# A change to a kernel

A Trainium2 kernel in raw Bass. Each change is traced through the code before it is run; then its result is given, and at the end why.

## The kernel

This version passes the check below. Parts that the changes do not touch are left out, as marked.

~~~python
class Chain:
    def __init__(self, engine, done):
        self.engine, self.done, self.count = engine, done, 0
    def step(self, instruction):
        self.count += 1
        instruction.then_inc(self.done, 1)
        self.engine.wait_ge(self.done, self.count)
def vit_tower(nc, A, out, stop):
    import concourse.bass as bass
    from concourse import mybir
    from contextlib import ExitStack
    F32, BF16, I32, U32 = mybir.dt.float32, mybir.dt.bfloat16, mybir.dt.int32, mybir.dt.uint32
    ALU, ACT, AX = mybir.AluOpType, mybir.ActivationFunctionType, mybir.AxisListType
    ts, ds = bass.ts, bass.ds
    P = 128
    IMAGES, S, D = 64, 51, 64
    T = IMAGES * S
    TILES = (T + P - 1) // P
    TP = TILES * P
    BANK = 512
    PATCH_COLS, STRIDE_COLS, PATCH_ROWS, NH, NW = 25, 12, 64, 3, 17
    GROUP = 8
    GCOLS = GROUP * S
    GROUPS = IMAGES // GROUP
    CHUNKS = [(c, min(BANK, TP - c)) for c in range(0, TP, BANK)]
    EDGES = A["L0_ffn_edge_index"].shape[1]
    EC = EDGES // P
    LN_EPS = 1e-5
    top = ExitStack()
    sb = lambda name, shape, dt=F32, ctx=top: ctx.enter_context(nc.sbuf_tensor(name, shape, dt))
    stage_semaphores, serial = [], [0]
    def sem(name, ctx=top):
        if ctx is top:
            return ctx.enter_context(nc.semaphore(name))
        serial[0] += 1
        stage_semaphores.append(nc.alloc_semaphore("%s_%d" % (name, serial[0])))
        return stage_semaphores[-1]
    psum = top.enter_context(nc.psum_tensor("psum", [P, 8 * BANK], F32))
    def bank(k, n=1):
        return psum[:, k * BANK:(k + n) * BANK]
    tok = sb("tok", [P, TILES, D])
    feat = sb("feat", [P, TP])
    ident = sb("ident", [P, P])
    ones_col = sb("ones_col", [P, 1])
    table = nc.dram_tensor("node_table", (TP, 20), F32, kind="Internal").ap()
    W, loads = {}, {}
# ... lines 47 to 58 stand in the diff
    def bias64(part, name, n, src):
        W[name] = take(n)
        loads.setdefault(part, []).append((W[name][D:D + 1], src))
    def row(ap):
        return ap.rearrange("(a n) -> a n", a=1)
    def column(ap):
        return ap.rearrange("(n a) -> n a", a=1)
    def spread(ap, n):
        return ap.rearrange("(a n) -> a n", a=1).broadcast_to([n, ap.shape[0]])
    tw = A["L0_tok_weight"].rearrange("(r c) o -> r c o", c=PATCH_COLS)
    W["tok"] = sb("w_tok", [P, 13, D])
# ... lines 70 to 82 left out
    for n in ("att_src", "att_dst", "b_gat", "ln_gamma", "ln_beta"):
        weight("gat", n, [P, 16], spread(A["L0_ffn_" + n], P))
    W["f0w1"] = take(4 * P).rearrange("p (e h) -> p e h", h=P)
    loads["ffn0"] = [(W["f0w1"][0:D], A["L0_ffn_W1"].rearrange("e d h -> d e h"))]
# ... lines 87 to 137 stand in the diff
                engine.dma_start(tile if isinstance(tile, bass.AP) else tile[:], src).then_inc(loaded[part], 16)
    def wait_weights(engine, part):
        engine.wait_ge(loaded[part], 16 * len(loads[part]))
    def ap(x):
        return x if isinstance(x, bass.AP) else x[:]
    SORTS = 2
    SC = EC // SORTS
    SLOTS = 8
# ... lines 146 to 154 stand in the diff
    def tokens_and_keys():
# ... lines 156 to 196 stand in the diff
            pool.wait_ge(consts_done, 1)
            nc.gpsimd.memset(ones_col[:], 1.0).then_inc(consts_done, 1)
            pool.wait_ge(consts_done, 2)
            nc.gpsimd.memset(feat[0:D, T:TP], 0.0).then_inc(consts_done, 1)
            pool.wait_ge(consts_done, 3)
            chain.step(nc.gpsimd.memset(ident[:], 0.0))
            nc.gpsimd.affine_select(out=ident[:], in_=ident[:], compare_op=ALU.not_equal, fill=1.0, base=0,
                                    pattern=[[-1, P]], channel_multiplier=1).then_inc(consts_done, 1)
            pool.wait_ge(counted, 1)
# ... lines 206 to 241 stand in the diff
            chain.step(nc.vector.tensor_reduce(count[:, 0:1], eights[:], AX.X, ALU.add))
            chain.step(nc.vector.tensor_scalar(trips[:], count[:, 0:1], float(DEPTH - 1), None, ALU.add))
            chain.step(nc.vector.tensor_scalar(trips[:], trips[:], 2, None, ALU.arith_shift_right))
            base = 0
            for c in range(SORTS):
                part = key[:, c * SC:(c + 1) * SC]
                n_eights = dve.value_load(eights[0:1, c:c + 1], min_val=1, max_val=SC // 8)
                with dve.Fori(0, n_eights) as i:
                    nc.vector.max(top8[:], part).then_inc(sort_done[c], 1)
                    dve.wait_ge(sort_done[c], i * 2 + 1)
                    nc.vector.memset(spare[:, 0:1], 0.0)
                    nc.vector.tensor_copy(order[:, ds((base + i) * 8, 8)], top8[:])
                    nc.vector.match_replace(part, top8[:], part, -1.0).then_inc(sort_done[c], 1)
# ... lines 255 to 260 stand in the diff
            chain.step(nc.vector.tensor_scalar(field[:], as_int[:], 12, 127, ALU.arith_shift_right, ALU.bitwise_and))
# ... lines 262 to 268 stand in the diff
        mean = sb(name + "mean", [P, TILES], F32, ctx)
        var = sb(name + "var", [P, TILES], F32, ctx)
# ... lines 271 to 275 left out
        block = ctx.enter_context(nc.Block())
# ... lines 277 to 279 left out
        def _(dve):
            chain = Chain(dve, dve_done)
            nc.vector.memset(eps[:], LN_EPS)
            chain.step(nc.vector.tensor_reduce(mean[:], z3, AX.X, ALU.add))
            chain.step(nc.vector.tensor_scalar(mean[:], mean[:], 1.0 / D, None, ALU.mult))
            chain.step(nc.vector.tensor_tensor(tok[:], z3, wide(mean), ALU.subtract))
            chain.step(nc.vector.tensor_tensor(squares[:], tok[:], tok[:], ALU.mult))
            nc.vector.tensor_reduce(var[:], squares[:], AX.X, ALU.add).then_inc(var_done, 1)
            dve.wait_ge(std_done, 1)
            chain.step(nc.vector.reciprocal(mean[:], var[:]))
            nc.vector.tensor_tensor(tok[:], tok[:], wide(mean), ALU.mult).then_inc(tok_done, 1)
        @block.scalar
        def _(act):
            act.wait_ge(var_done, 1)
            nc.scalar.activation(var[:], var[:], ACT.Sqrt, bias=eps[:, 0:1], scale=1.0 / D).then_inc(std_done, 1)
            for c, (start, n) in enumerate(CHUNKS):
                act.wait_ge(turned, c + 1)
                nc.scalar.copy(feat[0:D, start:start + n], bank(c)[0:D, 0:n]).then_inc(copied, 1)
        @block.tensor
        def _(pe):
            pe.wait_ge(tok_done, 1)
            for c, (start, n) in enumerate(CHUNKS):
                for j in range(n // P):
                    mm = nc.tensor.transpose(bank(c)[0:D, j * P:(j + 1) * P], tok[:, start // P + j, :], ident[:])
                mm.then_inc(turned, 1)
# ... lines 305 to 313 left out
    def attention0():
        ctx = ExitStack()
        local = lambda name, shape, dt=F32: sb(name, shape, dt, ctx)
        mark = lambda name: sem(name, ctx)
# ... lines 318 to 322 left out
        high, total = local("high", [S, 2, GROUP]), local("total", [S, 2, GROUP])
        mixT = local("mixT", [D + 1, TP])
        proj_done, proj_copied, v_done, v_copied, m_done = (mark(n) for n in ("proj_done", "proj_copied", "v_done", "v_copied", "m_done"))
# ... lines 326 to 331 stand in the diff
        @block.tensor
        def _(pe):
            wait_weights(pe, "attn0")
# ... lines 335 to 342 left out
            pe.wait_ge(mixT_set, 6)
# ... lines 344 to 382 left out
            pe.wait_ge(mix_copied, GROUPS)
            pe.wait_ge(mixT_set, 6)
            close_block(pe, z, lambda t: [(mixT[:, t * P:(t + 1) * P], W["a0o"][:])]).then_inc(z_done, 1)
        @block.scalar
        def _(act):
            wait_weights(act, "attn0")
# ... lines 389 to 395 left out
            act.wait_ge(mixT_set, 6)
            for g in range(GROUPS):
                act.wait_ge(exp_in, g + 1)
                nc.scalar.activation(prob[:, g % 2], prob[:, g % 2], ACT.Exp, scale=D ** -0.5).then_inc(exp_done, 1)
                act.wait_ge(pT_done, g + 1)
                nc.scalar.copy(probT[0:S, g % 2].rearrange("p a b -> p (a b)"), bank(5)[0:S, 0:GCOLS]).then_inc(pT_copied, 1)
                act.wait_ge(mix_done, g + 1)
                nc.scalar.copy(mixT[0:D, g * GCOLS:(g + 1) * GCOLS], bank(6 + g % 2)[0:D, 0:GCOLS]).then_inc(mix_copied, 1)
        @block.gpsimd
        def _(pool):
            nc.gpsimd.memset(qT[D:P, :], 0.0).then_inc(mixT_set, 1)
            nc.gpsimd.memset(kT[D:P, :], 0.0).then_inc(mixT_set, 1)
            pool.wait_ge(mixT_set, 2)
            nc.gpsimd.memset(v[:], 0.0).then_inc(mixT_set, 1)
            nc.gpsimd.memset(probT[:], 0.0).then_inc(mixT_set, 1)
            pool.wait_ge(mixT_set, 4)
# ... lines 412 to 417 stand in the diff
            wait_weights(dve, "attn0")
            dve.wait_ge(mixT_set, 6)
            for g in range(GROUPS):
# ... lines 421 to 430 left out
            for g in range(GROUPS):
# ... lines 432 to 437 left out
                ins = nc.vector.tensor_tensor(prob[:, g % 2], s3, wide(high), ALU.subtract)
                ins.then_inc(exp_in, 1)
# ... lines 440 to 449 left out
    def per(x, n):
        return x.rearrange("p (t a) -> p t a", a=1).broadcast_to([P, TILES, n])
# ... lines 452 to 462 left out
    def top_two(chain, name, ctx, scores, E, exp_wanted, exp_given):
# ... lines 464 to 468 left out
        nc.vector.tensor_tensor(m2[:], m2[:], m1[:], ALU.subtract).then_inc(exp_wanted, 1)
# ... lines 470 to 478 left out
    HEADS, FIELDS = 4, 20
    def graph_gates():
        ctx = ExitStack()
        local = lambda name, shape, dt=F32: sb(name, shape, dt, ctx)
        mark = lambda name: sem(name, ctx)
        nodes = local("nodes", [P, TILES, FIELDS])
        a_dst = local("a_dst", [P, TILES, HEADS])
        dst_parts = local("dst_parts", [P, 3, TILES * HEADS], BF16)
        rest = local("rest", [P, TILES * HEADS])
# ... lines 488 to 493 stand in the diff
            mark1(n) for n in ("h_done", "nodes_ready", "table_ready", "high_ready", "high_known", "dve_done1"))
        block = inner.enter_context(nc.Block())
        @block.tensor
        def _(pe):
            wait_weights(pe, "gat")
# ... lines 499 to 504 stand in the diff
            chain = Chain(dve, dve_done1)
# ... lines 506 to 511 stand in the diff
                chain.step(nc.vector.tensor_tensor(work[:], nodes[:, :, 0:16], att, ALU.mult))
                ins = nc.vector.tensor_reduce(dst, work[:].rearrange("p t (h k) -> p t h k", k=4), AX.X, ALU.add)
                chain.step(ins)
# ... lines 515 to 523 left out
        def _(pool):
            nc.gpsimd.iota(lane_index[:], [[1, P]], base=0, channel_multiplier=0,
                           allow_small_or_imprecise_dtypes=True).then_inc(high_known, 1)
            pool.wait_ge(nodes_ready, 1)
            nc.gpsimd.partition_all_reduce(high_all[:], high[:], P, bass.bass_isa.ReduceOp.max).then_inc(high_known, 1)
            pool.wait_ge(high_known, 2)
        @block.sync
        def _(sp):
# ... lines 532 to 537 stand in the diff
        mark2 = lambda name: sem(name, inner)
        ring = lambda name, n, shape, dt=F32: [local2("%s%d" % (name, q), shape, dt) for q in range(n)]
        idx = ring("idx", DEPTH, [P, SLOTS], U32)
        got = ring("got", DEPTH, [P, SLOTS, FIELDS])
# ... lines 542 to 556 left out
        block = inner.enter_context(nc.Block())
# ... lines 558 to 560 left out
        def _(pool):
            n = n_trips(pool)
            with pool.Fori(0, n) as i:
                for q in range(DEPTH):
# ... lines 565 to 567 left out
                    nc.gpsimd.tensor_copy(idx[q][:], edge_src[:, ds(i * (DEPTH * SLOTS) + SLOTS * q, SLOTS)]).then_inc(idx_ready, 1)
# ... lines 569 to 632 left out
        def _(dve):
            dve.sem_inc(got_free, DEPTH)
            STEPS = 4
            def masks(q, col):
# ... lines 637 to 640 left out
                nc.vector.tensor_tensor(is_hi[q % DEPTH][:], lanes(TILES), slots(edge_dhi, TILES), ALU.is_equal).then_inc(hot_ready, 1)
# ... lines 642 to 644 left out
            with dve.Fori(0, n) as i:
                for q in range(DEPTH):
                    g1 = i * DEPTH + (q + 1)
                    def step(ins, k):
                        ins.then_inc(dve_done2, 1)
                        dve.wait_ge(dve_done2, i * (DEPTH * STEPS) + (q * STEPS + k))
# ... lines 651 to 664 left out
                    nc.vector.tensor_tensor(logit[:, 0], logit[:, 0], logit[:, 1], ALU.subtract).then_inc(exp_wanted, 1)
# ... lines 666 to 678 left out
        inner.close()
        inner = ExitStack()
# ... lines 681 to 687 stand in the diff
        dve_done3, own_wanted, own_given, std_wanted, std_given, pair_wanted, pair_given = (mark3(n) for n in (
            "dve_done3", "own_wanted", "own_given", "std_wanted", "std_given", "pair_wanted", "pair_given"))
        block = inner.enter_context(nc.Block())
        shared = {}
        @block.vector
        def _(dve):
# ... lines 694 to 708 stand in the diff
            chain.step(nc.vector.tensor_scalar(own[:, 0], sums[:, :, 16:20], 1e-16, None, ALU.add))
            chain.step(nc.vector.reciprocal(own[:, 0], own[:, 0]))
            chain.step(nc.vector.tensor_tensor(grouped(mixed[:]), grouped(sums[:, :, 0:16]), each4(own[:, 0]), ALU.mult))
# ... lines 712 to 717 left out
            nc.vector.tensor_reduce(var[:], work[:], AX.X, ALU.add).then_inc(std_wanted, 1)
# ... lines 719 to 725 left out
            gap, finish = top_two(chain, "g0", inner, scores[:], 4, pair_wanted, pair_given)
            shared["gap"] = gap
            chain.step(finish())
# ... lines 729 to 735 stand in the diff
            nc.scalar.activation(shared["gap"][:], shared["gap"][:], ACT.Exp).then_inc(pair_given, 1)
        inner.close()
        ctx.close()
    def experts(name, part, E, HC, w1, b1, w2, b2, z):
        ctx = ExitStack()
        mark = lambda n: sem(name + n, ctx)
        hidden = sb(name + "hidden", [P, 2, E * HC, BANK], F32, ctx)
        weighed = sb(name + "weighed", [P, 2, E, D], F32, ctx)
        h_done, gelu_done, y_done, y_read, z_part, dve_done = (
            mark(n) for n in ("h_done", "gelu_done", "y_done", "y_read", "z_part", "dve_done"))
        block = ctx.enter_context(nc.Block())
        M = E * HC
        @block.tensor
        def _(pe):
            wait_weights(pe, part)
            done_tiles = 0
            def up(c):
                start, n = CHUNKS[c]
                for m in range(M):
                    k = c * M + m
                    if k >= 4:
                        pe.wait_ge(gelu_done, k - 3)
                    nc.tensor.matmul(bank(k % 4)[:, 0:n], w1[:, m, :], feat[:, start:start + n],
                                     start=True, stop=True).then_inc(h_done, 1)
            def down(c):
                start, n = CHUNKS[c]
                pe.wait_ge(gelu_done, (c + 1) * M)
# ... lines 763 to 779 left out
        def _(act):
            wait_weights(act, part)
            for c, (start, n) in enumerate(CHUNKS):
                if c >= 2:
                    act.wait_ge(y_done, CHUNKS[c - 1][0] // P)
                for m in range(M):
                    k = c * M + m
                    act.wait_ge(h_done, k + 1)
                    nc.scalar.activation(hidden[:, c % 2, m, 0:n], bank(k % 4)[:, 0:n], ACT.Gelu,
                                         bias=b1[:, m:m + 1]).then_inc(gelu_done, 1)
# ... lines 790 to 809 left out
    def recurrent1():
        ctx = ExitStack()
        local = lambda name, shape, dt=F32: sb(name, shape, dt, ctx)
        mark = lambda name: sem(name, ctx)
# ... lines 814 to 832 left out
        block = ctx.enter_context(nc.Block())
        @block.gpsimd
        def _(pool):
            nc.gpsimd.iota(step_no[:], [[1, S]], base=0, channel_multiplier=0,
                           allow_small_or_imprecise_dtypes=True).then_inc(pool_done, 1)
            nc.gpsimd.memset(x_re[:, T:TP], 0.0).then_inc(x_set, 1)
            nc.gpsimd.memset(x_im[:, T:TP], 0.0).then_inc(x_set, 1)
        @block.tensor
        def _(pe):
# ... lines 842 to 851 left out
            for t in range(TILES):
                cols = slice(t * P, (t + 1) * P)
                nc.tensor.matmul(z[:, t * D:(t + 1) * D], x_re[:, cols], W["C_re"][:], start=True, stop=False)
# ... lines 855 to 858 left out
        def _(act):
            wait_weights(act, "attn1")
            nc.scalar.activation(decay[:], W["nu"][:], ACT.Exp).then_inc(exps, 1)
            nc.scalar.activation(gamma[:], W["gamma_log"][:], ACT.Exp).then_inc(exps, 1)
            act.wait_ge(exps, 2)
            nc.scalar.activation(decay[:], decay[:], ACT.Exp, scale=-1.0).then_inc(exps, 1)
            act.wait_ge(angles_ready, 1)
            nc.scalar.activation(wave[:], angle[:], ACT.Sin).then_inc(sines, 1)
        @block.vector
        def _(dve):
# ... lines 869 to 871 left out
            chain.step(nc.vector.tensor_scalar(angle[:, 1], step_no[:], W["theta"][:, 0:1], None, ALU.mult))
# ... lines 873 to 881 left out
            nc.vector.tensor_scalar(c_minus[:], W["C_im"][:], -1.0, None, ALU.mult)
            chain.step(nc.vector.tensor_scalar(keep[0:D], ident[0:D, 0:D], W["D"][:, 0:1], None, ALU.mult))
# ... lines 884 to 892 left out
            for g in range(GROUPS):
# ... lines 894 to 898 left out
                ins = nc.vector.tensor_tensor(u4[:, 3], re, over_group(wave_in, 1), ALU.mult)
# ... lines 900 to 910 left out
                cols = slice(g * GCOLS, (g + 1) * GCOLS)
# ... lines 912 to 916 left out
    def single_expert1():
        ctx = ExitStack()
        local = lambda name, shape, dt=F32: sb(name, shape, dt, ctx)
        mark = lambda name: sem(name, ctx)
# ... lines 921 to 929 left out
        (h_done, gelu_done, g_done, exp_wanted, exp_given, y_done, y_read, z_part, dve_done) = (mark1(n) for n in (
            "h_done", "gelu_done", "g_done", "exp_wanted", "exp_given", "y_done", "y_read", "z_part", "dve_done"))
        block = inner.enter_context(nc.Block())
        @block.tensor
        def _(pe):
# ... lines 935 to 940 left out
                    nc.tensor.matmul(bank(k % 4)[:, 0:n], W["f1w1"][:, c * P:(c + 1) * P], feat[:, start:start + n],
                                     start=True, stop=True).then_inc(h_done, 1)
                    k += 1
            pe.wait_ge(gelu_done, k)
            for t in range(TILES):
                cols = slice(t * P, (t + 1) * P)
                g = bank(6)[:, t * E:(t + 1) * E]
                nc.tensor.matmul(g, hidden[:, 0, cols], W["f1wg"][:, 0], start=True, stop=False)
                nc.tensor.matmul(g, hidden[:, 1, cols], W["f1wg"][:, 1], start=False, stop=False)
                mm = nc.tensor.matmul(g, feat[:, cols], W["f1bg"], start=False, stop=True)
            mm.then_inc(g_done, 1)
            for t in range(TILES):
                cols = slice(t * P, (t + 1) * P)
# ... lines 954 to 957 left out
                    nc.tensor.matmul(y, hidden[:, c, cols], W["f1wd"][:, c].rearrange("p e d -> p (e d)"),
                                     start=(c == 0), stop=False)
                nc.tensor.matmul(y, feat[:, cols], W["f1bd"], start=False, stop=True).then_inc(y_done, 1)
        @block.scalar
        def _(act):
            wait_weights(act, "ffn1")
            k = 0
            for start, n in CHUNKS:
                for c in range(2):
                    act.wait_ge(h_done, k + 1)
                    nc.scalar.activation(hidden[:, c, start:start + n], bank(k % 4)[:, 0:n], ACT.Gelu,
                                         bias=W["f1b1"][:, c:c + 1]).then_inc(gelu_done, 1)
                    k += 1
            act.wait_ge(exp_wanted, 1)
            nc.scalar.activation(score[:], score[:], ACT.Exp).then_inc(exp_given, 1)
# ... lines 973 to 998 left out
    def regrouped2():
        ctx = ExitStack()
        local = lambda name, shape, dt=F32: sb(name, shape, dt, ctx)
        mark = lambda name: sem(name, ctx)
        H, HD, R = 8, 8, IMAGES
# ... lines 1004 to 1006 left out
        qkv = qkv_all[0:R]
# ... lines 1008 to 1015 left out
        mixed = local("mixed2", [S, D, R])
# ... lines 1017 to 1027 left out
        block = ctx.enter_context(nc.Block())
        @block.gpsimd
        def _(pool):
            nc.gpsimd.memset(qkv_all[R:P, 0:2], 0.0).then_inc(pad_set, 1)
            nc.gpsimd.memset(mixT[D:P, :], 0.0).then_inc(pad_set, 1)
            pool.wait_ge(pad_set, 2)
            nc.gpsimd.memset(mixT[0:D, T:TP], 0.0).then_inc(pad_set, 1)
# ... lines 1035 to 1108 left out
        def _(dve):
            chain = Chain(dve, dve_done)
            wait_weights(dve, "attn2")
            for pair in range(PAIRS):
                n = min(2, S - 2 * pair)
                dve.wait_ge(p_done, pair + 1)
                for j in range(n):
                    c = 2 * pair + j
                    ins = nc.vector.tensor_tensor(
# ... lines 1118 to 1127 left out
            nc.vector.tensor_copy(q_wide[:], q_top[:].rearrange("p (c a) -> p c a", a=1).broadcast_to([QUARTER, 4, R])).then_inc(qw_done, 1)
# ... lines 1129 to 1131 left out
            nc.vector.tensor_tensor(q3, q3, wide, ALU.subtract).then_inc(q_wanted, 1)
# ... lines 1133 to 1137 left out
            nc.vector.tensor_reduce(q_sum[:], q3, AX.X, ALU.add).then_inc(qs_ready, 1)
# ... lines 1139 to 1146 left out
    def routed2():
        ctx = ExitStack()
        local = lambda name, shape, dt=F32: sb(name, shape, dt, ctx)
        mark = lambda name: sem(name, ctx)
# ... lines 1151 to 1159 left out
        block = ctx.enter_context(nc.Block())
        @block.gpsimd
        def _(pool):
            nc.gpsimd.memset(h2[:, T:TP], 0.0).then_inc(pad_set, 1)
        @block.vector
        def _(dve):
            chain = Chain(dve, dve_done)
            wait_weights(dve, "ffn2")
            for l in range(2):
# ... lines 1169 to 1171 left out
                chain.step(nc.vector.tensor_tensor(ww[:, l, :, 0:P], ww[:, l, :, 0:P], eye, ALU.add))
                chain.step(nc.vector.tensor_scalar(ww[:, l, :, P], W["f2br"][:, l], W["f2bs"][:, l:l + 1], None, ALU.add))
# ... lines 1174 to 1180 stand in the diff
                        ins = nc.vector.tensor_copy(mine[q][l][:], ww[:, l, ds(e, 1), :].rearrange("p a o -> p (a o)"))
                    ins.then_inc(staged, 1)
        @block.tensor
        def _(pe):
            wait_weights(pe, "ffn2")
# ... lines 1186 to 1188 left out
                nc.tensor.matmul(bank(c % 2)[:, 0:n], W["f2wi"][:], feat[:, start:start + n],
                                 start=True, stop=True).then_inc(in_done, 1)
# ... lines 1191 to 1200 left out
            pe.wait_ge(two_read, IMAGES + 2)
            pe.wait_ge(pad_set, 1)
            close_block(pe, z, lambda t: [(h2[:, t * P:(t + 1) * P], W["f2wo"][:])], W["f2bo"][:]).then_inc(z_done, 1)
        @block.scalar
        def _(act):
            wait_weights(act, "ffn2")
            for c, (start, n) in enumerate(CHUNKS):
                act.wait_ge(in_done, c + 1)
                nc.scalar.activation(h0[:, start:start + n], bank(c % 2)[:, 0:n], ACT.Relu,
                                     bias=W["f2bi"][:, 0:1]).then_inc(in_read, 1)
# ... lines 1211 to 1222 left out
    def heads3():
        ctx = ExitStack()
        local = lambda name, shape, dt=F32: sb(name, shape, dt, ctx)
        mark = lambda name: sem(name, ctx)
        H, HALF = 8, 64
# ... lines 1228 to 1230 left out
        values = [local("values%d" % q, [P, 2, H // 2 * D]) for q in range(2)]
# ... lines 1232 to 1243 left out
        block = ctx.enter_context(nc.Block())
        @block.gpsimd
        def _(pool):
            for q in range(2):
                nc.gpsimd.memset(x[q][:], 0.0).then_inc(ready, 1)
                nc.gpsimd.memset(prob[q][:], 0.0).then_inc(ready, 1)
            pool.wait_ge(ready, 4)
            for half in (keys[0], keys[1], wkq, wvo, mixT):
                nc.gpsimd.memset(half[D:P], 0.0).then_inc(ready, 1)
            pool.wait_ge(ready, 9)
            nc.gpsimd.memset(mixT[0:D, T:TP], 0.0).then_inc(ready, 1)
# ... lines 1255 to 1258 left out
                nc.tensor.matmul(bank(0)[0:D, h * D:(h + 1) * D], W["a3k"][:, h], W["a3q"][:, h], start=True, stop=True)
                mm = nc.tensor.matmul(bank(1)[0:D, (h % 2 * 4 + h // 2) * D:(h % 2 * 4 + h // 2 + 1) * D], W["a3k"][:, h],
                                      W["a3o"][:, h], start=True, stop=True)
# ... lines 1262 to 1357 left out
                def step(ins, k):
                    ins.then_inc(dve_done, 1)
                    dve.wait_ge(dve_done, steps_before + k)
# ... lines 1361 to 1394 left out
        block = inner.enter_context(nc.Block())
        @block.tensor
        def _(pe):
            wait_weights(pe, "ffn3")
            for t in range(TILES):
                g = bank(6)[:, t * 8:(t + 1) * 8]
                mm = nc.tensor.matmul(g, feat[:, t * P:(t + 1) * P], W["f3wg"], start=True, stop=True)
            mm.then_inc(g_done, 1)
        @block.vector
        def _(dve):
            chain = Chain(dve, dve_done)
            dve.wait_ge(g_done, 1)
            chain.step(nc.vector.tensor_copy(score[:], bank(6)[:, 0:TILES * 8].rearrange("p (t e) -> p t e", e=8)))
            gap, finish = top_two(chain, "g3", inner, score[:], 8, exp_wanted, exp_given)
            shared["gap"] = gap
            chain.step(finish())
        @block.scalar
        def _(act):
            act.wait_ge(exp_wanted, 1)
            nc.scalar.activation(shared["gap"][:], shared["gap"][:], ACT.Exp).then_inc(exp_given, 1)
# ... lines 1415 to 1426 left out
    written = sem("written")
    block = ctx.enter_context(nc.Block())
    @block.sync
    def _(sp):
        rows_out = out.rearrange("b s d -> (b s) d")
        whole = T // P
        sp.dma_start(rows_out[0:whole * P].rearrange("(t p) d -> p t d", p=P), tok[:, 0:whole, :]).then_inc(written, 16)
        sp.dma_start(rows_out[whole * P:T], tok[0:T - whole * P, whole, :]).then_inc(written, 16)
        for part in loads:
            wait_weights(sp, part)
        sp.wait_ge(written, 32)
# ... lines 1438 to 1441 left out
    A = {k: np.asarray(v) for k, v in inputs.items() if k not in ("L3_attn_wv",)}
    for n in ("L0_attn_Wq", "L0_attn_Wk", "L0_attn_Wv", "L0_attn_Wo", "L2_attn_Wq", "L2_attn_Wk", "L2_attn_Wv",
              "L2_ffn_Wi", "L2_ffn_Wo", "L0_ffn_b1"):
        A[n] = A[n].T
    for n in ("L0_ffn_att_src", "L0_ffn_att_dst"):
        A[n] = A[n].reshape(16)
# ... lines 1448 to 1456 left out
def kernel(**inputs):
# ... lines 1458 to 1464 left out
           for k, a in arrays.items()}
    out = nc.dram_tensor("out", (64, 51, 64), mybir.dt.float32, kind="ExternalOutput").ap()
    vit_tower(nc, aps, out, STOP)
    r = run(nc, [{"in_" + k: a for k, a in arrays.items()}], core_ids=[0])
    return r.results[0]["out"]
STOP = 8
~~~

## The check

Each version is built for the chip and then run in the instruction-level simulator with its race detector on. The run must end, and the outputs must be finite and agree with the reference within bounds. A version can fail by a data race, a semaphore race, a deadlock, NaN or inf, wrong values, a read of memory that it has not written, or a refusal by the build. The simulator fills memory that was never written with NaN and refuses most reads of bytes that still belong to an earlier tile.

## Change 1, to the kernel above

~~~diff
--- before.py
+++ after.py
@@ -47,12 +47,13 @@
     def weight(part, name, shape, src):
         W[name] = sb("w_" + name, shape)
         loads.setdefault(part, []).append((W[name], src))
-    padded = sb("padded", [P, 5200])
+    padded = {"layer 0": sb("padded0", [P, 976])}
     padded_end = [0]
     def take(n):
         padded_end[0] += n
-        assert padded_end[0] <= padded.shape[1]
-        return padded[:, padded_end[0] - n:padded_end[0]]
+        tile = list(padded.values())[-1]
+        assert padded_end[0] <= tile.shape[1]
+        return tile[:, padded_end[0] - n:padded_end[0]]
     def weight64(part, name, n, src):
         W[name] = take(n)
         loads.setdefault(part, []).append((W[name][0:D], src))
@@ -87,51 +88,56 @@
     weight("ffn0", "f0b1", [P, 4], A["L0_ffn_b1"])
     weight("ffn0", "f0w2", [P, 4, D], A["L0_ffn_W2"].rearrange("e h d -> h e d"))
     bias64("ffn0", "f0b2", 4 * D, A["L0_ffn_b2"].rearrange("(a e) d -> a (e d)", a=1))
-    for n in ("B_re", "B_im"):
-        weight64("attn1", n, P, A["L1_attn_" + n])
-    for n in ("C_re", "C_im"):
-        weight("attn1", n, [P, D], A["L1_attn_" + n])
-    weight("attn1", "D", [D, 1], column(A["L1_attn_D"]))
-    for n in ("nu", "theta", "gamma_log"):
-        weight("attn1", n, [P, 1], column(A["L1_attn_" + n]))
-    weight64("ffn1", "f1w1", 256, A["L1_ffn_W1"])
-    weight("ffn1", "f1b1", [P, 2], A["L1_ffn_b1"])
-    weight("ffn1", "f1wg", [P, 2, 8], A["L1_ffn_Wg"].rearrange("(c p) e -> p c e", p=P))
-    bias64("ffn1", "f1bg", 8, row(A["L1_ffn_bg"]))
-    W["f1wd"] = sb("w_f1wd", [P, 2, 8, D])
-    for c in range(2):
-        loads["ffn1"].append((W["f1wd"][:, c], A["L1_ffn_Wd"][:, c * P:(c + 1) * P, :].rearrange("e p d -> p e d")))
-    bias64("ffn1", "f1bd", 8 * D, A["L1_ffn_bd"].rearrange("(a e) d -> a (e d)", a=1))
-    W["a2"] = take(3 * D).rearrange("p (i d) -> p i d", i=3)
-    W["a2b"] = sb("w_a2b", [D, 3, D])
-    loads["attn2"] = []
-    for i, n in enumerate("qkv"):
-        loads["attn2"] += [(W["a2"][0:D, i], A["L2_attn_W" + n]), (W["a2b"][:, i], spread(A["L2_attn_b" + n], D))]
-    weight64("ffn2", "f2wi", P, A["L2_ffn_Wi"])
-    weight("ffn2", "f2bi", [P, 1], column(A["L2_ffn_bi"]))
-    W["f2w"] = sb("w_f2w", [P, 2, 16, P + 1])
-    weight("ffn2", "f2ws", [P, 2, P], A["L2_ffn_Ws"].rearrange("l i o -> i l o"))
-    weight("ffn2", "f2bs", [P, 2], A["L2_ffn_bs"])
-    weight("ffn2", "f2br", [P, 2, 16], A["L2_ffn_br"])
-    weight("ffn2", "f2wo", [P, D], A["L2_ffn_Wo"])
-    bias64("ffn2", "f2bo", D, row(A["L2_ffn_bo"]))
-    for layer in range(2):
-        loads["ffn2"].append((W["f2w"][:, layer, :, 0:P], A["L2_ffn_Wr"][layer].rearrange("e i o -> i e o")))
-    route = sb("route", [1, IMAGES], I32)
-    loads["ffn2"].append((route, row(A["L2_ffn_route_id"])))
-    weight("attn3", "a3q", [D, 8, D], A["L3_attn_wq"].rearrange("h e d -> e h d"))
-    weight("attn3", "a3k", [D, 8, D], A["L3_attn_wk"].rearrange("h e d -> e h d"))
-    weight("attn3", "a3o", [D, 8, D], A["L3_attn_wo"].rearrange("(h e) d -> e h d", e=D))
-    weight64("ffn3", "f3wg", 8, A["L3_ffn_Wg"])
-    loads["ffn3"].append((W["f3wg"][D:D + 1], row(A["L3_ffn_bg"])))
-    W["f3w1"] = take(16 * P).rearrange("p (m h) -> p m h", h=P)
-    W["f3w2"] = sb("w_f3w2", [P, 16, D])
-    for e in range(8):
-        loads["ffn3"] += [(W["f3w1"][0:D, 2 * e:2 * e + 2], A["L3_ffn_W1"][e].rearrange("d (c h) -> d c h", c=2)),
-                          (W["f3w2"][:, 2 * e:2 * e + 2], A["L3_ffn_W2"][e].rearrange("(c h) d -> h c d", c=2))]
-    weight("ffn3", "f3b1", [P, 16], A["L3_ffn_b1"])
-    bias64("ffn3", "f3b2", 8 * D, A["L3_ffn_b2"].rearrange("(a e) d -> a (e d)", a=1))
-    loaded = {part: sem("loaded_" + part) for part in loads}
+    route = []
+    def later_weights():
+        padded["layers 1-3"] = sb("padded1", [P, 4224])
+        padded_end[0] = 0
+        for n in ("B_re", "B_im"):
+            weight64("attn1", n, P, A["L1_attn_" + n])
+        for n in ("C_re", "C_im"):
+            weight("attn1", n, [P, D], A["L1_attn_" + n])
+        weight("attn1", "D", [D, 1], column(A["L1_attn_D"]))
+        for n in ("nu", "theta", "gamma_log"):
+            weight("attn1", n, [P, 1], column(A["L1_attn_" + n]))
+        weight64("ffn1", "f1w1", 256, A["L1_ffn_W1"])
+        weight("ffn1", "f1b1", [P, 2], A["L1_ffn_b1"])
+        weight("ffn1", "f1wg", [P, 2, 8], A["L1_ffn_Wg"].rearrange("(c p) e -> p c e", p=P))
+        bias64("ffn1", "f1bg", 8, row(A["L1_ffn_bg"]))
+        W["f1wd"] = sb("w_f1wd", [P, 2, 8, D])
+        for c in range(2):
+            loads["ffn1"].append((W["f1wd"][:, c], A["L1_ffn_Wd"][:, c * P:(c + 1) * P, :].rearrange("e p d -> p e d")))
+        bias64("ffn1", "f1bd", 8 * D, A["L1_ffn_bd"].rearrange("(a e) d -> a (e d)", a=1))
+        W["a2"] = take(3 * D).rearrange("p (i d) -> p i d", i=3)
+        W["a2b"] = sb("w_a2b", [D, 3, D])
+        loads["attn2"] = []
+        for i, n in enumerate("qkv"):
+            loads["attn2"] += [(W["a2"][0:D, i], A["L2_attn_W" + n]), (W["a2b"][:, i], spread(A["L2_attn_b" + n], D))]
+        weight64("ffn2", "f2wi", P, A["L2_ffn_Wi"])
+        weight("ffn2", "f2bi", [P, 1], column(A["L2_ffn_bi"]))
+        W["f2w"] = sb("w_f2w", [P, 2, 16, P + 1])
+        weight("ffn2", "f2ws", [P, 2, P], A["L2_ffn_Ws"].rearrange("l i o -> i l o"))
+        weight("ffn2", "f2bs", [P, 2], A["L2_ffn_bs"])
+        weight("ffn2", "f2br", [P, 2, 16], A["L2_ffn_br"])
+        weight("ffn2", "f2wo", [P, D], A["L2_ffn_Wo"])
+        bias64("ffn2", "f2bo", D, row(A["L2_ffn_bo"]))
+        for layer in range(2):
+            loads["ffn2"].append((W["f2w"][:, layer, :, 0:P], A["L2_ffn_Wr"][layer].rearrange("e i o -> i e o")))
+        route.append(sb("route", [1, IMAGES], I32))
+        loads["ffn2"].append((route[0], row(A["L2_ffn_route_id"])))
+        weight("attn3", "a3q", [D, 8, D], A["L3_attn_wq"].rearrange("h e d -> e h d"))
+        weight("attn3", "a3k", [D, 8, D], A["L3_attn_wk"].rearrange("h e d -> e h d"))
+        weight("attn3", "a3o", [D, 8, D], A["L3_attn_wo"].rearrange("(h e) d -> e h d", e=D))
+        weight64("ffn3", "f3wg", 8, A["L3_ffn_Wg"])
+        loads["ffn3"].append((W["f3wg"][D:D + 1], row(A["L3_ffn_bg"])))
+        W["f3w1"] = take(16 * P).rearrange("p (m h) -> p m h", h=P)
+        W["f3w2"] = sb("w_f3w2", [P, 16, D])
+        for e in range(8):
+            loads["ffn3"] += [(W["f3w1"][0:D, 2 * e:2 * e + 2], A["L3_ffn_W1"][e].rearrange("d (c h) -> d c h", c=2)),
+                              (W["f3w2"][:, 2 * e:2 * e + 2], A["L3_ffn_W2"][e].rearrange("(c h) d -> h c d", c=2))]
+        weight("ffn3", "f3b1", [P, 16], A["L3_ffn_b1"])
+        bias64("ffn3", "f3b2", 8 * D, A["L3_ffn_b2"].rearrange("(a e) d -> a (e d)", a=1))
+    loaded = {part: sem("loaded_" + part) for part in (
+        "tok", "attn0", "gat", "ffn0", "attn1", "ffn1", "attn2", "ffn2", "attn3", "ffn3")}
     def load(engine, *parts):
         for part in parts:
             for tile, src in loads[part]:
@@ -146,9 +152,12 @@
     DEPTH = 4
     LEAD = 2
     EP = EC + (LEAD + DEPTH) * SLOTS
+    LOW, HIGH = 64, TP // 64
+    COUNTED = 256
     edge_src = sb("edge_src", [P, EP], U32)
-    edge_dlo = sb("edge_dlo", [P, EP])
-    edge_dhi = sb("edge_dhi", [P, EP])
+    edge_dlo = sb("edge_dlo", [P, EP], BF16)
+    edge_dhi = sb("edge_dhi", [P, EP], BF16)
+    last_edges = sb("last_edges", [LOW, HIGH])
     eights = sb("eights", [P, SORTS], I32)
     trips = sb("trips", [P, 1], I32)
     MAX_TRIPS = EC // SLOTS // DEPTH
@@ -156,41 +165,47 @@
         ctx = ExitStack()
         local = lambda name, shape, dt=F32: sb(name, shape, dt, ctx)
         mark = lambda name: sem(name, ctx)
-        rows = local("rows", [P, 2, GROUP * NH, 224])
-        e_src, e_dst = local("e_src", [P, EC], I32), local("e_dst", [P, EC], I32)
-        key, valid, order = local("key", [P, EC]), local("valid", [P, EC]), local("order", [P, EP])
-        field = local("field", [P, EP], I32)
-        as_int = local("as_int", [P, EP], I32)
+        TG = 4
+        T_GROUPS, T_COLS = IMAGES // TG, TG * S
+        COUNTINGS = EC // COUNTED
+        rows = local("rows", [P, 2, TG * NH, 224])
+        e_src, e_dst = local("e_src", [P, EP], I32), local("e_dst", [P, EP], I32)
+        key, order = local("key", [P, EC]), local("order", [P, EP])
+        digits = local("digits", [P, EC], I32)
+        lo_of, hi_of = local("lo_of", [P, EC], BF16), local("hi_of", [P, EC], BF16)
+        lo_mask = local("lo_mask", [P, LOW, COUNTED], BF16)
+        hi_mask = local("hi_mask", [P, 2, HIGH, COUNTED], BF16)
         top8, spare = local("top8", [P, 8]), local("spare", [1, 2])
         count, most = local("count", [P, SORTS]), local("most", [P, SORTS])
         rows_in = [mark("rows_in0"), mark("rows_in1")]
         padded_clear = mark("padded_clear")
-        edges_in, patches_done, gelu_done, counted, most_known = (
-            mark(n) for n in ("edges_in", "patches_done", "gelu_done", "counted", "most_known"))
+        edges_in, patches_done, gelu_done, counted, most_known, lo_ready, hi_ready, masks_used = (
+            mark(n) for n in ("edges_in", "patches_done", "gelu_done", "counted", "most_known", "lo_ready", "hi_ready",
+                              "masks_used"))
         dve_done, consts_done, pool_done = mark("dve_done"), mark("consts_done"), mark("pool_done")
         sort_done = [mark("sort_done") for c in range(SORTS)]
         block = ctx.enter_context(nc.Block())
         @block.sync
         def _(sp):
+            for h, t in enumerate((e_dst, e_src)):
+                sp.dma_start(t[:, 0:EC], A["L0_ffn_edge_index"][1 - h].rearrange("(p c) -> p c", p=P)).then_inc(edges_in, 16)
             load(sp, "tok")
-            for h, t in enumerate((e_src, e_dst)):
-                sp.dma_start(t[:], A["L0_ffn_edge_index"][h].rearrange("(p c) -> p c", p=P)).then_inc(edges_in, 16)
-            for g in range(GROUPS):
+            for g in range(T_GROUPS):
                 if g >= 2:
                     sp.wait_ge(patches_done, g - 1)
                 for half in range(2):
-                    img = A["x"][g * GROUP:(g + 1) * GROUP, 0, 0:NH * PATCH_ROWS, half:224]
+                    img = A["x"][g * TG:(g + 1) * TG, 0, 0:NH * PATCH_ROWS, half:224]
                     for n in range(NH):
                         sp.dma_start(
                             rows[64 * half:64 * half + 64, g % 2, n::NH, 0:224 - half],
                             img[:, n * PATCH_ROWS:(n + 1) * PATCH_ROWS, :].rearrange("b r c -> r b c"),
                         ).then_inc(rows_in[g % 2], 16)
             sp.wait_ge(padded_clear, 1)
-            load(sp, *[p for p in loads if p != "tok"])
+            load(sp, "attn0", "gat", "ffn0")
         @block.gpsimd
         def _(pool):
             chain = Chain(pool, pool_done)
-            nc.gpsimd.memset(padded[:], 0.0).then_inc(padded_clear, 1)
+            nc.gpsimd.memset(padded["layer 0"][:], 0.0).then_inc(padded_clear, 1)
             pool.wait_ge(padded_clear, 1)
             chain.step(nc.gpsimd.memset(feat[D:P, :], 0.0))
             nc.gpsimd.memset(feat[D:D + 1, :], 1.0).then_inc(consts_done, 1)
@@ -206,36 +221,72 @@
             nc.gpsimd.partition_all_reduce(most[:], count[:], P, bass.bass_isa.ReduceOp.max).then_inc(most_known, 1)
         @block.tensor
         def _(pe):
+            def count_edges(c):
+                pe.wait_ge(lo_ready, c + 1)
+                pe.wait_ge(hi_ready, c + 1)
+                for j in range(COUNTED):
+                    mm = nc.tensor.matmul(bank(4)[0:LOW, 0:HIGH], lo_mask[:, :, j], hi_mask[:, c % 2, :, j],
+                                          start=(c == 0 and j == 0), stop=(c == COUNTINGS - 1 and j == COUNTED - 1))
+                mm.then_inc(masks_used, 1)
             wait_weights(pe, "tok")
-            for g in range(GROUPS):
+            counted_now = 0
+            for g in range(T_GROUPS):
                 pe.wait_ge(rows_in[g % 2], 16 * 2 * NH * (g // 2 + 1))
                 if g >= 2:
                     pe.wait_ge(gelu_done, g - 1)
                 for k in range(13):
                     K = P if k < 12 else PATCH_ROWS
-                    mm = nc.tensor.matmul(bank(g % 2)[0:D, 0:GCOLS], W["tok"][0:K, k, :],
+                    mm = nc.tensor.matmul(bank(g % 2)[0:D, 0:T_COLS], W["tok"][0:K, k, :],
                                           rows[0:K, g % 2, :, 2 * k:2 * k + STRIDE_COLS * (NW - 1) + 1:STRIDE_COLS],
                                           start=(k == 0), stop=(k == 12))
                 mm.then_inc(patches_done, 1)
+                if g % 3 == 0 and g > 0:
+                    count_edges(counted_now)
+                    counted_now += 1
+            for c in range(counted_now, COUNTINGS):
+                count_edges(c)
         @block.scalar
         def _(act):
             wait_weights(act, "tok")
-            for g in range(GROUPS):
+            for g in range(T_GROUPS):
                 act.wait_ge(patches_done, g + 1)
-                nc.scalar.activation(feat[0:D, g * GCOLS:(g + 1) * GCOLS], bank(g % 2)[0:D, 0:GCOLS], ACT.Gelu,
+                nc.scalar.activation(feat[0:D, g * T_COLS:(g + 1) * T_COLS], bank(g % 2)[0:D, 0:T_COLS], ACT.Gelu,
                                      bias=W["tok_b"][:, 0:1]).then_inc(gelu_done, 1)
             act.wait_ge(consts_done, 4)
         @block.vector
         def _(dve):
             chain = Chain(dve, dve_done)
+            dst, src, part_of, fits = e_dst[:, 0:EC], e_src[:, 0:EC], digits[:], order[:, 0:EC]
             dve.wait_ge(edges_in, 32)
-            nc.vector.tensor_scalar(order[:, 0:EC], e_src[:], float(T - 1), None, ALU.min)
-            chain.step(nc.vector.tensor_scalar(valid[:], e_dst[:], float(T), None, ALU.is_lt))
-            nc.vector.tensor_reduce(count[:], valid[:].rearrange("p (s c) -> p s c", s=SORTS), AX.X, ALU.add).then_inc(counted, 1)
-            chain.step(nc.vector.scalar_tensor_tensor(key[:], e_dst[:], 4096.0, order[:, 0:EC], ALU.mult, ALU.add))
-            chain.step(nc.vector.scalar_tensor_tensor(key[:], key[:], 1.0, valid[:], ALU.add, ALU.mult))
+            chain.step(nc.vector.tensor_scalar(part_of, dst, 63, None, ALU.bitwise_and))
+            chain.step(nc.vector.tensor_copy(lo_of[:], part_of))
+            nc.vector.tensor_scalar(fits, src, float(T - 1), None, ALU.is_lt)
+            chain.step(nc.vector.tensor_scalar(part_of, dst, 6, None, ALU.arith_shift_right))
+            nc.vector.scalar_tensor_tensor(hi_of[:], fits, 64.0, part_of, ALU.mult, ALU.add)
+            chain.step(nc.vector.tensor_scalar(key[:], dst, float(T), None, ALU.is_lt))
+            chain.step(nc.vector.tensor_tensor(fits, fits, key[:], ALU.mult))
+            nc.vector.tensor_reduce(count[:], fits.rearrange("p (s c) -> p s c", s=SORTS), AX.X, ALU.add).then_inc(counted, 1)
+            chain.step(nc.vector.scalar_tensor_tensor(key[:], dst, 4096.0, src, ALU.mult, ALU.add))
+            chain.step(nc.vector.scalar_tensor_tensor(key[:], key[:], 1.0, fits, ALU.add, ALU.mult))
             chain.step(nc.vector.tensor_scalar(key[:], key[:], -1.0, None, ALU.add))
             chain.step(nc.vector.memset(order[:], -1.0))
+            def mask_high(c):
+                cols = hi_of[:, c * COUNTED:(c + 1) * COUNTED]
+                for lane in range(HIGH - 1):
+                    ins = nc.vector.tensor_scalar(hi_mask[:, c % 2, lane], cols, float(lane), None, ALU.is_equal)
+                ins.then_inc(hi_ready, 1)
+            for q in range(2):
+                nc.vector.memset(hi_mask[:, q, HIGH - 1], 0.0)
+            mask_high(0)
+            for c in range(COUNTINGS):
+                if c >= 1:
+                    dve.wait_ge(masks_used, c)
+                cols = lo_of[:, c * COUNTED:(c + 1) * COUNTED]
+                for lane in range(LOW):
+                    ins = nc.vector.tensor_scalar(lo_mask[:, lane], cols, float(lane), None, ALU.is_equal)
+                ins.then_inc(lo_ready, 1)
+                if c + 1 < COUNTINGS:
+                    mask_high(c + 1)
             dve.wait_ge(most_known, 1)
             chain.step(nc.vector.tensor_scalar(eights[:], most[:], 7.0, 8.0, ALU.add, ALU.max))
             chain.step(nc.vector.tensor_scalar(eights[:], eights[:], 3, None, ALU.arith_shift_right))
@@ -255,6 +306,7 @@
                     dve.wait_ge(sort_done[c], i * 2 + 2)
                     nc.vector.memset(spare[:, 1:2], 0.0)
                 base = base + n_eights
+            as_int, field = e_dst, e_src
             chain.step(nc.vector.tensor_copy(as_int[:], order[:]))
             chain.step(nc.vector.tensor_scalar(field[:], as_int[:], 4095, None, ALU.bitwise_and))
             chain.step(nc.vector.tensor_scalar(edge_src[:], field[:], float(T - 1), None, ALU.min))
@@ -262,7 +314,10 @@
             chain.step(nc.vector.tensor_copy(edge_dlo[:], field[:]))
             chain.step(nc.vector.tensor_scalar(field[:], as_int[:], 19, None, ALU.arith_shift_right))
             chain.step(nc.vector.tensor_copy(edge_dhi[:], field[:]))
+            dve.wait_ge(masks_used, COUNTINGS)
+            chain.step(nc.vector.tensor_copy(last_edges[:], bank(4)[0:LOW, 0:HIGH]))
         ctx.close()
+        later_weights()
     def norm(name, z):
         ctx = ExitStack()
         mark = lambda n: sem(name + n, ctx)
@@ -326,6 +381,7 @@
         s_done, s_read, exp_in, exp_done, p_done, pT_done, pT_copied, mix_done, mix_copied, dve_done, mixT_set, z_done = (
             mark(n) for n in ("s_done", "s_read", "exp_in", "exp_done", "p_done", "pT_done", "pT_copied", "mix_done",
                               "mix_copied", "dve_done", "mixT_set", "z_done"))
+        padded_clear = mark("padded_clear1")
         z = psum[:, 0:TILES * D]
         block = ctx.enter_context(nc.Block())
         PCH = [(c, min(BANK, T - c)) for c in range(0, T, BANK)]
@@ -412,6 +468,12 @@
             nc.gpsimd.memset(mixT[0:D, T:TP], 0.0).then_inc(mixT_set, 1)
             pool.wait_ge(mixT_set, 5)
             nc.gpsimd.memset(mixT[D:D + 1, :], 1.0).then_inc(mixT_set, 1)
+            pool.wait_ge(mixT_set, 6)
+            nc.gpsimd.memset(padded["layers 1-3"][:], 0.0).then_inc(padded_clear, 1)
+        @block.sync
+        def _(sp):
+            sp.wait_ge(padded_clear, 1)
+            load(sp, *[part for part in loads if part not in ("tok", "attn0", "gat", "ffn0")])
         @block.vector
         def _(dve):
             chain = Chain(dve, dve_done)
@@ -488,6 +550,9 @@
         work = local("work", [P, TILES, 16])
         high, high_all = local("high_src", [P, HEADS]), local("high_all", [P, HEADS])
         zeros = local("zeros", [P, 260])
+        last_row = local("last_row", [P, FIELDS])
+        from_last = local("from_last", [P, TILES])
+        last_in = mark("last_in")
         inner = ExitStack()
         mark1 = lambda name: sem(name, inner)
         h_done, nodes_ready, table_ready, high_ready, high_known, dve_done1 = (
@@ -499,6 +564,9 @@
             for t in range(TILES):
                 mm = nc.tensor.matmul(bank(0)[:, 16 * t:16 * t + 16], feat[:, t * P:(t + 1) * P], W["gat"][:],
                                       start=True, stop=True)
+            for odd in range(2):
+                mm = nc.tensor.matmul(bank(1)[odd * LOW:(odd + 1) * LOW, 0:TILES], ident[0:LOW, 0:LOW],
+                                      last_edges[:, odd:HIGH:2], start=True, stop=True)
             mm.then_inc(h_done, 1)
         @block.vector
         def _(dve):
@@ -506,6 +574,7 @@
             wait_weights(dve, "gat")
             nc.vector.memset(zeros[:], 0.0)
             dve.wait_ge(h_done, 1)
+            nc.vector.tensor_copy(from_last[:], bank(1)[:, 0:TILES])
             chain.step(nc.vector.tensor_copy(nodes[:, :, 0:16], bank(0)[:, 0:16 * TILES].rearrange("p (t f) -> p t f", f=16)))
             for w, dst in (("att_src", nodes[:, :, 16:20]), ("att_dst", a_dst[:])):
                 att = W[w][:].rearrange("p (a f) -> p a f", a=1).broadcast_to([P, TILES, 16])
@@ -532,6 +601,7 @@
             sp.wait_ge(nodes_ready, 1)
             sp.dma_start(table.rearrange("(t p) f -> p t f", p=P), nodes[:]).then_inc(table_ready, 16)
             sp.wait_ge(table_ready, 16)
+            sp.dma_start(last_row[:], spread(table[T - 1], P)).then_inc(last_in, 16)
         inner.close()
         inner = ExitStack()
         local2 = lambda name, shape, dt=F32: sb(name, shape, dt, inner)
@@ -681,7 +751,7 @@
         local3 = lambda name, shape, dt=F32: sb(name, shape, dt, inner)
         mark3 = lambda name: sem(name, inner)
         sums = local3("sums", [P, TILES, FIELDS])
-        own = local3("own", [P, 2, TILES, HEADS])
+        own = local3("own", [P, 3, TILES, HEADS])
         mixed = local3("mixed", [P, TILES, 16])
         mean, var, eps = local3("mean", [P, TILES]), local3("var", [P, TILES]), local3("eps", [P, 1])
         scores = local3("scores", [P, TILES, HEADS])
@@ -694,15 +764,23 @@
             chain = Chain(dve, dve_done3)
             nc.vector.memset(eps[:], LN_EPS)
             high4 = high_all[:].rearrange("p (a h) -> p a h", a=1).broadcast_to([P, TILES, HEADS])
+            row4 = lambda x: x.rearrange("p (a h) -> p a h", a=1).broadcast_to([P, TILES, HEADS])
             nc.vector.tensor_tensor(own[:, 0], nodes[:, :, 16:20], a_dst[:], ALU.add)
-            chain.step(nc.vector.tensor_tensor(own[:, 1], a_dst[:], high4, ALU.add))
+            nc.vector.tensor_tensor(own[:, 2], a_dst[:], high4, ALU.add)
+            dve.wait_ge(last_in, 16)
+            chain.step(nc.vector.tensor_tensor(own[:, 1], a_dst[:], row4(last_row[:, 16:20]), ALU.add))
             chain.step(nc.vector.scalar_tensor_tensor(own[:], own[:], 0.2, own[:], ALU.mult, ALU.max))
-            nc.vector.tensor_tensor(own[:, 0], own[:, 0], own[:, 1], ALU.subtract).then_inc(own_wanted, 1)
+            nc.vector.tensor_tensor(own[:, 0], own[:, 0], own[:, 2], ALU.subtract)
+            nc.vector.tensor_tensor(own[:, 1], own[:, 1], own[:, 2], ALU.subtract).then_inc(own_wanted, 1)
             dve.wait_ge(own_given, 1)
             grouped = lambda x: x.rearrange("p t (h k) -> p t h k", k=4)
             each4 = lambda x: x.rearrange("p t (h a) -> p t h a", a=1).broadcast_to([P, TILES, HEADS, 4])
+            chain.step(nc.vector.tensor_tensor(own[:, 1], own[:, 1], per(from_last[:], HEADS), ALU.mult))
+            nc.vector.tensor_tensor(sums[:, :, 16:20], own[:, 0], own[:, 1], ALU.add)
+            nc.vector.tensor_tensor(grouped(mixed[:]), each4(own[:, 1]), grouped(
+                last_row[:, 0:16].rearrange("p (a f) -> p a f", a=1).broadcast_to([P, TILES, 16])), ALU.mult)
             chain.step(nc.vector.tensor_tensor(grouped(sums[:, :, 0:16]), grouped(nodes[:, :, 0:16]), each4(own[:, 0]), ALU.mult))
-            chain.step(nc.vector.tensor_copy(sums[:, :, 16:20], own[:, 0]))
+            chain.step(nc.vector.tensor_tensor(sums[:, :, 0:16], sums[:, :, 0:16], mixed[:], ALU.add))
             for k in range(2):
                 part = sums[:, k * HALF:(k + 1) * HALF, :]
                 chain.step(nc.vector.tensor_tensor(part, part, bank(4 + k)[:, 0:260].rearrange("p (t f) -> p t f", f=FIELDS), ALU.add))
@@ -729,7 +807,7 @@
         @block.scalar
         def _(act):
             act.wait_ge(own_wanted, 1)
-            nc.scalar.activation(own[:, 0], own[:, 0], ACT.Exp).then_inc(own_given, 1)
+            nc.scalar.activation(own[:, 0:2], own[:, 0:2], ACT.Exp).then_inc(own_given, 1)
             act.wait_ge(std_wanted, 1)
             nc.scalar.activation(var[:], var[:], ACT.Sqrt, bias=eps[:, 0:1], scale=1.0 / 16).then_inc(std_given, 1)
             act.wait_ge(pair_wanted, 1)
@@ -1174,7 +1252,7 @@
             dve.sem_inc(two_read, 2)
             with dve.Fori(0, IMAGES // 2) as i:
                 for q in range(2):
-                    e = dve.value_load(route[0:1, ds(i * 2 + q, 1)], min_val=0, max_val=15)
+                    e = dve.value_load(route[0][0:1, ds(i * 2 + q, 1)], min_val=0, max_val=15)
                     dve.wait_ge(two_read, i * 2 + (q + 1))
                     dve.sem_inc(dve_passed, 1)
                     for l in range(2):
~~~

### Trace

1. The diff in order.
   - `padded` becomes two tiles, 976 and 4224 columns, and `take` uses the newest.
   - Later weights move into `later_weights()`; `route` becomes a list; `loaded` gets a fixed name tuple.
   - `edge_dlo` and `edge_dhi` become BF16; `last_edges` [64, 52] is new.
   - Tokens stage: 16 groups of 4 images, new DVE filtering and masks, counting matmuls in bank 4, semaphores `lo_ready`, `hi_ready`, `masks_used`.
   - attention0: Pool memset of the second padded tile, then sync loads.
   - graph_gates: bank 1 matmuls, `from_last`, `last_row`, `last_in`.
   - Final gate block: `own` gets three planes and an extra term. routed2 uses `route[0]`.

2. Padded columns. The second tile takes B 256, f1w1 256, f1bg 8, f1bd 512, a2 192, f2wi 128, f2bo 64, f3wg 8, f3w1 2048 and f3b2 512, which is 3984, under 4224. The first takes 512 + 256 = 768 plus the attn0 and gat takes, whose lines are left out; 208 columns remain, room for three 64-wide weights and one 16-wide. Nothing printed contradicts it.

3. Who clears and loads the second tile? `later_weights()` runs after `ctx.close()` and before attention0 is traced. Pool waits `mixT_set` 6, memsets the tile and increments `padded_clear`; sync waits 1, then loads. The ten names in `loaded` cover the printed parts, and `loads` holds the late ones when the filter runs. Tokens-stage locals under the new tiles had their DMAs consumed inside that stage: `rows_in` is waited by PE, `edges_in` by DVE. The first readers wait through `wait_weights`. Closed.

4. Patch groups. T_COLS = 204 = 12·17 columns, and 16·204 = 3264 = T. For g = 0 and 1 the PE waits 96; for g = 2, 192; for g = 15, 16·6·8 = 768. Sync waits `patches_done` g − 1 before refilling slot g % 2, so the reader of that slot has finished. Highest column read in the upper half is 2·11 + 192 = 214, under the 223 written. Closed.

5. Filtering. `fits` is src < T − 1 and lives in `order`. `hi_of = fits*64 + (dst >> 6)`, so fitting edges have values of at least 64 and match none of lanes 0 to 50. An edge with src ≥ T − 1 and dst < 3264 has hi ≤ 50 and is counted; dst ≥ 3264 has hi ≥ 51 and is dropped. BF16 holds every integer to 256; larger values round but stay far above 50.
   `key` gets the dst test, multiplies into `fits`, and is then rebuilt as dst·4096 + src. For kept edges the maximum is below 3264·4096 = 13.4 million, under 2^24, exact. Others become 0, then −1. Is `fits` destroyed too soon by `memset(order, -1.0)`? The reduce for `counted` and the product on `key` come before it, with `Chain` waits between. The unstepped `fits` write is followed by a stepped instruction on VectorE, a strict FIFO, before its first read. Closed.

6. Mask ring. Mask high 0 fills slot 0, with both lane-51 memsets ahead of it. c = 0 fills `lo_mask`, raises `lo_ready` to 1, then fills high slot 1. c = 1 waits `masks_used` 1, refills `lo_mask`, then writes high slot 0, last read by counting 0. A middle c = 4 waits 4 and then writes slot 1, last read by counting 3. The increment sits on counting c's last matmul, and the Trainium skill's TensorE page says matmuls complete in program order. No overwrite of live masks.

7. Does the PE call `count_edges` too often? g = 3, 6, 9, 12 and 15 give five calls before the tail. COUNTINGS = EC / 256, and EC comes from an input shape not printed. With EC = 1024 COUNTINGS would be 4, and the fifth call would wait `lo_ready` 5 for ever. With EC = 2048 it is 8: five plus three in the tail. Does space tell them apart? At 2048 the old tokens stage used rows 43008, edge and key tiles 57920 and about 104 KB persistent, near 205 KB, which fits. The halved rows, BF16 tables and aliasing of `as_int, field = e_dst, e_src` look sized for 2048. This stays a residual risk.

8. Space at EC = 2048, EP = 2096. Locals: rows 21504, e tiles 16768, key 8192, order 8384, digits 8192, lo_of and hi_of 8192, lo_mask 32768, hi_mask 53248: 157248. Persistent: tok 6656, feat 13312, ident 512, edge_src 8384, BF16 pair 8384, last_edges 208, w_tok 3328, padded0 3904, f0w2 1024, gat tiles 320: 46032. Sum 203280 plus small left-out weights, against about 212992. Margin about 9.5 KB before the small tiles that this sum leaves out.

9. Counting operands: stationary [128, 64] and moving [128, 52], both BF16 with step 256, output bank 4 partitions 0–63. `start` only at c = 0, j = 0; patch matmuls start in banks 0 and 1, so, as the PSUM page has it, their clear cannot touch bank 4. DVE copies bank 4 only after `masks_used` reaches COUNTINGS, so no PE write overlaps. Lane 51 is written zero, so no NaN enters.

10. Aliases `as_int` and `field`: the copy writes all EP columns before reads, and original edges were last read before the sort. Padding −1 gives dlo 127 and dhi −1, exact in BF16, matching no tile. Some readers of `edge_dlo` are left out.

11. Reassembly. For odd = 0, t = 0 the column is hi 0, node = lo, output partitions 0–63. For odd = 1, t = 25 the column is hi 51 and node = 3264 + lo, zero. Thus bank 1 holds node t·128 + p. Output start 64 is a legal column tile, and the two starts touch different quadrants. `h_done` is on the last matmul, so the DVE copy sees both halves.

12. `last_row`: sync waits `table_ready` 16, then reads row T − 1 from DRAM, written by then. The destination belongs to `ctx`, not `inner`, so closing `inner` does not recycle it. DVE waits `last_in` 16 before its first read.

13. Final sums. Plane 2 is the bound, plane 1 the last source, plane 0 self. Both subtractions precede `own_wanted` on the same FIFO; ACT exponentiates planes 0 and 1. Plane 1 is multiplied by `from_last` with a step. The denominator is own0 + own1; `mixed` holds own1 times the last row's features and is added to `sums` after a step, before being overwritten. This equals the removed edges' contribution once each.

14. Weighing. Every printed ordering closes; the riskiest new access is the reuse of `lo_mask` and `hi_mask`, closed by `dve.wait_ge(masks_used, c)`. The remaining doubts are the edge count against five in-loop counts and left-out BF16 readers. The forecast is a pass.

Verdict before the run: it passes the check (chance of passing: 77 in 100).

### Result

The version passed the check.

## Why change 1 passed

A near version was refused by the build:

~~~text
AssertionError: tensor_scalar: the bit-vector op pair op0=bitwise_and, op1=bypass needs in0 and out of the same dtype, got in0 dt.int32 and out dt.uint32 (the compiler back end: "TSP bitVec op cannot do cast, so input/output dtype must match")
  line 1544, in kernel: vit_tower(nc, aps, out, STOP)
  line 1499, in vit_tower: stage()
  line 255, in tokens_and_keys: @block.vector
  line 260, in _: chain.step(nc.vector.tensor_scalar(part_of, dst, 63, None, ALU.bitwise_and))
~~~

From that version to this one:

~~~diff
--- before.py
+++ after.py
@@ -172,4 +172,5 @@
         e_src, e_dst = local("e_src", [P, EP], I32), local("e_dst", [P, EP], I32)
         key, order = local("key", [P, EC]), local("order", [P, EP])
+        digits = local("digits", [P, EC], I32)
         lo_of, hi_of = local("lo_of", [P, EC], BF16), local("hi_of", [P, EC], BF16)
         lo_mask = local("lo_mask", [P, LOW, COUNTED], BF16)
@@ -256,5 +257,5 @@
         def _(dve):
             chain = Chain(dve, dve_done)
-            dst, src, part_of, fits = e_dst[:, 0:EC], e_src[:, 0:EC], edge_src[:, 0:EC], order[:, 0:EC]
+            dst, src, part_of, fits = e_dst[:, 0:EC], e_src[:, 0:EC], digits[:], order[:, 0:EC]
             dve.wait_ge(edges_in, 32)
             chain.step(nc.vector.tensor_scalar(part_of, dst, 63, None, ALU.bitwise_and))
@@ -1545,3 +1546,3 @@
     r = run(nc, [{"in_" + k: a for k, a in arrays.items()}], core_ids=[0])
     return r.results[0]["out"]
-STOP = 2
+STOP = 8
~~~

The place that could most easily break is the digit split: `tensor_scalar(part_of, dst, 63, None, ALU.bitwise_and)`. `dst` is `e_dst[:, 0:EC]`, an I32 tile, so `part_of` must be I32 too. The line that keeps it right is `digits = local("digits", [P, EC], I32)`, reached through `digits[:]`.

In the near version `part_of` was `edge_src[:, 0:EC]`, and `edge_src` is declared U32. The message names that call and gives the rule: a bit-vector op pair needs in0 and out of one dtype, because it cannot cast; in0 was int32 and out uint32. The rule comes from the message, which quotes the compiler back end. The Trainium skill fits it, saying that in bit-vector mode the converters pass raw bits.

The same dtype serves `tensor_scalar(part_of, dst, 6, None, ALU.arith_shift_right)`. The bit ops after the sort use `as_int, field = e_dst, e_src`, both I32. `edge_src` gets its values from `ALU.min`, an arithmetic op, which the message does not cover.

The other main risk, mask reuse, is held by `dve.wait_ge(masks_used, c)`: at c = 4 high slot 1 is rewritten after counting 3.

On a chip. No chip run of this version is shown, and a pass in the simulator leaves that open.

The trace in hindsight. The forecast was right. Steps 6, 9, 11 and 13 carry it: mask reuse, bank 4, reassembly and the final sums. 

One gap: step 5 follows `part_of` by value and never compares its dtype with `dst`, the rule that refused the near version.

Step 7 guessed ("look sized for 2048"). The pass settles its doubt: five in-loop calls need COUNTINGS of at least 5, so EC is at least 1280. The exact EC stays unprinted, so step 8's 203280 remains conditional, though the space did suffice. Steps 2, 3 and 10 leaned on left-out takes and readers; the pass shows that the columns and the BF16 readers build and agree.

To carry over. When a change adds a bitwise or shift `tensor_scalar`, compare the declared dtypes of input and output tile, signedness included, especially where an existing tile is borrowed as scratch.
